# A change to a kernel

A Trainium2 kernel in raw Bass. Each change is traced through the code before it is run; then its result is given, and at the end why.

## The inputs

The reference program's inputs, by name, type and shape:

~~~text
L0_attn_x: float32 [2, 4096, 256]
L0_attn_ln1_w: float32 [256]
L0_attn_ln1_b: float32 [256]
L0_attn_Wqk: float32 [64, 256]
L0_attn_bqk: float32 [64]
L0_attn_Wv: float32 [512, 256]
L0_attn_bv: float32 [512]
L0_attn_Wg: float32 [512, 256]
L0_attn_bg: float32 [512]
L0_attn_Wo: float32 [256, 512]
L0_attn_bo: float32 [256]
L0_attn_ln2_w: float32 [256]
L0_attn_ln2_b: float32 [256]
L0_attn_gamma: float32 [4, 64]
L0_attn_beta: float32 [4, 64]
L0_attn_pos_emb: float32 [65]
L0_ffn_wg: float32 [32, 256]
L0_ffn_w1: float32 [32, 256, 256]
L0_ffn_w2: float32 [32, 256, 256]
L0_ffn_w3: float32 [32, 256, 256]
L0_ffn_sw1: float32 [256, 256]
L0_ffn_sw2: float32 [256, 256]
L0_ffn_sw3: float32 [256, 256]
~~~

## The kernel

This version passes the check below. Parts that the changes do not touch are left out, as marked.

~~~python
import concourse.bass as bass
from concourse import mybir
from contextlib import ExitStack
# ... lines 4 to 10 stand in the diff
    AX = mybir.AxisListType.X
    NT, D = x.shape
    NBATCH = 2
    S = NT // NBATCH
    H = wv_t.shape[1]
    QK = wqk_t.shape[1]
    HALF = QK // 2
    BLK = 512
    TB = BLK // P
    NB = S // BLK
    KD, KH = D // P, H // P
    E = w1.shape[0]
    TOPK = 4
    GRP, EG = 8, E // 8
    CAP = max(1, int(1.25 * NT * TOPK / E))
# ... lines 26 to 33 stand in the diff
    ZW = 512
    NPOS = pos_emb.shape[0]
    MAXREL = (NPOS - 1) // 2
    NBLK = NBATCH * NB
    NC, N0 = NT // (CH * P), NT // (CH * P)
    def dram(name, shape, dt):
        return nc.dram_tensor(name, shape, dt).ap()
    xh_d, xl_d = dram("xh_d", [NBLK, P, KD * BLK], F32R), dram("xl_d", [NBLK, P, KD * BLK], F32R)
# ... lines 42 to 48 stand in the diff
        def sb(name, shape, dt, c=ctx):
            return c.enter_context(nc.sbuf_tensor(name, shape, dt))
        def sem(name):
            return ctx.enter_context(nc.semaphore(name))
        cst = sb("cst", [P, consts.shape[1]], F32)
# ... lines 54 to 63 stand in the diff
        at = sb("at", [P, S], F32, cA)
        tri = sb("tri", [P, P], BF16, cA)
        ones_b = sb("ones_b", [P, P], BF16, cA)
        zero = sb("zero", [P, ZW], F32, cA)
        kvd, kvl = sb("kvd", [P, H], F32R, cA), sb("kvl", [P, H], F32R, cA)
# ... lines 69 to 71 left out
        wo = sb("wo", [P, KH, D], F32, cA)
        wr = sb("wr", [P, KD, E], F32, cA)
# ... lines 74 to 76 left out
        ob_r = sb("ob_r", [P, D], F32R, cA)
# ... lines 78 to 83 left out
        row_1 = sb("row_1", [P, TB, ROW], F32, cA)
        hit_all, hit_was = sb("hit_all", [P, E], F32, cA), sb("hit_was", [P, E], BF16, cA)
# ... lines 86 to 92 left out
        ob, obh, obl = sb("ob", [P, D], F32, c0), sb("obh", [P, D], F32R, c0), sb("obl", [P, D], F32R, c0)
# ... lines 94 to 100 left out
        xa = sb("xa", [P, TB, D], F32, c1)
        xn = sb("xn", [P, TB, D], F32, c1)
# ... lines 103 to 115 left out
        c2 = ExitStack()
        w2b, b2b = sb("w2b", [P, D], F32, c2), sb("b2b", [P, D], F32, c2)
        xb = sb("xb", [P, TB, D], F32, c2)
        gsb = [sb(f"gsb{i}", [P, BLK], F32, c2) for i in range(2)]
        og = sb("og", [P, KH, BLK], F32, c2)
        yo = sb("yo", [P, TB, D], F32, c2)
        yb, yn = sb("yb", [P, TB, D], F32, c2), sb("yn", [P, TB, D], F32, c2)
        x2b = sb("x2b", [P, TB, D], F32, c2)
        xft = sb("xft", [P, KD, BLK], F32, c2)
        st_1, st_2, st_3 = (sb(n, [P, TB, 6], F32, c2) for n in ("st_1", "st_2", "st_3"))
        mv_b = sb("mv_b", [P, 3 * TB, 2], F32, c2)
        sd_b, rs_b, nm_b = (sb(n, [P, 3 * TB], F32, c2) for n in ("sd_b", "rs_b", "nm_b"))
        lg = sb("lg", [P, TB, E], F32, c2)
        pr = sb("pr", [P, TB, E], F32, c2)
        mx, sm, s4, den = (sb(n, [P, TB], F32, c2) for n in ("mx", "sm", "s4", "den"))
        gs, mr_g, kneg = (sb(n, [P, TB, GRP], F32, c2) for n in ("gs", "mr_g", "kneg"))
        top_g, top_e, top_s = (sb(n, [P, TB, 8], F32, c2) for n in ("top_g", "top_e", "top_s"))
        msk, mr_e, prh = (sb(n, [P, TB, E], F32, c2) for n in ("msk", "mr_e", "prh"))
# ... lines 134 to 139 stand in the diff
        c3 = ExitStack()
        NXB = 5
        wld = sb("wld", [P, 3, KD, D], F32, c3)
        wh = [sb(f"wh{i}", [P, 3, KD, D], F32R, c3) for i in range(2)]
        wl = [sb(f"wl{i}", [P, 3, KD, D], F32R, c3) for i in range(2)]
        GC = 4
        xs = [sb(f"xs{i}", [P, CH, D], F32, c3) for i in range(GC)]
        ez = [sb(f"ez{i}", [P, CH, D], F32, c3) for i in range(GC)]
        eh = [sb(f"eh{i}", [P, KD, CH * P], F32R, c3) for i in range(2)]
        el = [sb(f"el{i}", [P, KD, CH * P], F32R, c3) for i in range(2)]
        sa = [sb(f"sa{i}", [P, KD, CH * P], F32, c3) for i in range(2)]
# ... lines 151 to 156 stand in the diff
        NF = NT // BLK
        x2r = sb("x2r", [P, NF, TB, D], F32, c3)
        yt = [sb(f"yt{i}", [P, TB, D], F32, c3) for i in range(GC)]
        yout = [sb(f"yout{i}", [P, TB, D], F32, c3) for i in range(2)]
        st_c = [sb(f"st_c{i}", [P, TB, 6], F32, c3) for i in range(2)]
        mv_c = [sb(f"mv_c{i}", [P, TB, 2], F32, c3) for i in range(2)]
# ... lines 163 to 169 stand in the diff
        ld_x, st_xh, st_xl, ld_xh = sem("ld_x"), sem("st_xh"), sem("st_xl"), sem("ld_xh")
        a_sd, a_xt, a_xh, a_u, a_ta, a_v, a_vh, a_pbh, a_kvl, a_kvd = (sem(n) for n in (
            "a_sd", "a_xt", "a_xh", "a_u", "a_ta", "a_v", "a_vh", "a_pbh", "a_kvl", "a_kvd"))
        d_stat, d_rs, d_xl, d_prod, d_head, d_pbl, d_vl, d_tab, d_at = (sem(n) for n in (
            "d_stat", "d_rs", "d_xl", "d_prod", "d_head", "d_pbl", "d_vl", "d_tab", "d_at"))
        g_xn, g_gam, g_hd = sem("g_xn"), sem("g_gam"), sem("g_hd")
        o_ln, o_rs, o_at, o_kv, d_kvs = sem("o_ln"), sem("o_rs"), sem("o_at"), sem("o_kv"), sem("d_kvs")
        p_x, p_u, p_v, p_ta, p_tb, p_kv, p_s = (sem(n) for n in (
            "p_x", "p_u", "p_v", "p_ta", "p_tb", "p_kv", "p_s"))
        ld_w2, ld_xb, st_x2 = sem("ld_w2"), sem("ld_xb"), sem("st_x2")
        st_xf, st_row = [sem(f"st_xf{i}") for i in range(NRB)], [sem(f"st_row{i}") for i in range(NRB)]
        g_w2 = sem("g_w2")
        a_gs, a_root, a_n1, a_n2, a_n3, a_yo, a_xft, a_exp = (sem(n) for n in (
            "a_gs", "a_root", "a_n1", "a_n2", "a_n3", "a_yo", "a_xft", "a_exp"))
        d_lql, d_og, d_st1, d_st2, d_st3, d_inv, d_x2, d_lg, d_hit, d_rec = (sem(n) for n in (
            "d_lql", "d_og", "d_st1", "d_st2", "d_st3", "d_inv", "d_x2", "d_lg", "d_hit", "d_rec"))
# ... lines 186 to 192 stand in the diff
        d_wl, d_el, d_hf, d_hl, d_sx = (sem(n) for n in ("d_wl", "d_el", "d_hf", "d_hl", "d_sx"))
        p_et, p_up, p_dn = sem("p_et"), sem("p_up"), sem("p_dn")
        ld_c, st_z, ld_y = ([sem(f"{n}{i}") for i in range(GC)] for n in ("ld_c", "st_z", "ld_y"))
        ld_r, st_out = sem("ld_r"), [sem("st_out0"), sem("st_out1")]
        d_cst, d_crs, a_csd, a_cn, g_out, o_c, o_cr = (sem(n) for n in ("d_cst", "d_crs", "a_csd", "a_cn", "g_out", "o_c", "o_cr"))
        block = ctx.enter_context(nc.Block())
        class Own:
            def __init__(self, eng, s, base):
                self.eng, self.s, self.base, self.n = eng, s, base, 0
            def step(self, ins):
                self.n += 1
                ins.then_inc(self.s, 1)
            def wait(self):
                self.eng.wait_ge(self.s, self.base + self.n)
        def settled(eng):
            eng.sem_inc(past[eng], 1)
        def meet(eng, name, n):
# ... lines 210 to 213 left out
            if eng in past:
                settled(eng)
        def attention(eng, name, pass_a, pass_b):
            for b in range(NBATCH):
                pass_a(b)
                meet(eng, name, b * 2 + 2)
                pass_b(b)
                meet(eng, name, b * 2 + 3)
        LAG = 4
        TAIL = ((4, 4, 4, 4), (3, 3, 3, 3))
        NTAIL = tuple(sum(t) for t in TAIL)
        def shared_of(b, m):
            i = m - NB
            first = sum(NTAIL[:b]) + sum(TAIL[b][:i])
            return list(range(first, first + TAIL[b][i])) if i >= 0 else []
        def last_shared(b):
            return sum(NTAIL[:b + 1]) - 1
# ... lines 231 to 237 left out
        def cols(m):
            return bass.ds(m * BLK, BLK)
        @block.sync
        def _(sp):
            sp.dma_start(pe_row[:, :], pos_emb.partition_broadcast(G64)).then_inc(s_pos, 16)
            for dst_, src in (
                (l1w[:, :], ln1_w), (l1b[:, :], ln1_b),
                (wraw[:, 0], wv_t.rearrange("(k p) n -> p k n", p=P)),
                (wraw[:, 1], wg_t.rearrange("(k p) n -> p k n", p=P)),
                (gbi[:, :], bg), (vb[:, :], bv.partition_broadcast(P)), (ob[:, :], bo.partition_broadcast(P)),
# ... lines 248 to 257 stand in the diff
            sp.wait_ge(s_toep, 16)
# ... lines 259 to 267 stand in the diff
                sp.dma_start(dst_[:, :, :], rows_at(x, g)).then_inc(done, 16)
            def pass_a(b):
                def next_x(g):
                    sp.wait_ge(g_xn, g)
                    load_x(xa, g, ld_x)
# ... lines 273 to 277 left out
                load_x(xa, b * NB, ld_x)
                next_x(b * NB + 1)
                store_parts(b * NB)
                def body(g, m, has_prev, ahead):
                    if ahead >= 2:
# ... lines 283 to 292 stand in the diff
                settled(sp)
            def load_w(parts):
                for j, w in enumerate(parts):
                    sp.dma_start(wld[:, j], w.rearrange("(k p) n -> p k n", p=P)).then_inc(ld_w, 16)
# ... lines 297 to 299 left out
            def store_z(n):
                sp.wait_ge(a_eo, n + 1)
                sp.dma_start(y_d[n * CH * P:(n + 1) * CH * P, :].rearrange("(p t) d -> p t d", t=CH), ez[n % GC][:, :, :]) \
                  .then_inc(st_z[n % GC], 16)
            def pass_b(b):
# ... lines 305 to 307 left out
                def body(g, m, on):
                    if on[3]:
                        sp.wait_ge(a_n3, g - 2)
                        q = (g - 3) % NRB
                        sp.dma_start(rows_at(xf_d, g - 3), rowb[q][:, :, 0:D]).then_inc(st_xf[q], 16)
# ... lines 313 to 317 left out
                    if m == NB - 1:
                        sp.wait_ge(p_lo, (b + 1) * (NB * KH))
                        load_w((sw1, sw3, sw2))
                        for n in range(shared_of(b, NB)[0], shared_of(b, NB)[0] + GC):
                            sp.wait_ge(st_xf[n // 2 % NRB], 16 * (n // 2 // NRB + 1))
                            load_c(n)
                    for n in shared_of(b, m):
                        ahead = n + GC
                        if ahead <= last_shared(b):
                            sp.wait_ge(p_et, n + 1)
                            sp.wait_ge(st_xf[ahead // 2 % NRB], 16 * (ahead // 2 // NRB + 1))
# ... lines 329 to 334 left out
                for q in range(NRB):
                    sp.wait_ge(st_xf[q], 16 * len(range(q, (b + 1) * NB, NRB)))
                if b + 1 < NBATCH:
                    for q in range(GC):
                        sp.wait_ge(st_z[q], 16 * len(range(q, NTAIL[0], GC)))
                settled(sp)
            attention(sp, "sp", pass_a, pass_b)
            for n in range(sum(NTAIL), NC):
# ... lines 343 to 353 stand in the diff
                store_z(n)
            def pair(i, first, last):
                sp.dma_start(x2r[:, i:i + 1, :, :], x2_d[i * BLK:(i + 1) * BLK, :].rearrange("(p o t) d -> p o t d", o=1, t=TB)) \
                  .then_inc(ld_r, 16)
                for c in range(2 * NCH):
                    e = i * 2 + c // NCH
                    if c % NCH == 0 and not (last and c >= NCH):
                        sp.wait_ge(d_wl, e + 3)
                        load_w((w1[e + 1, :, :], w3[e + 1, :, :], w2[e + 1, :, :]))
                    if not (last and c >= NCH):
                        sp.wait_ge(p_et, i * (2 * NCH) + (N0 + c + 1))
                        sp.wait_ge(d_sx, i * (2 * NCH) + (c + 1))
                        load_g(e + 1, c % NCH, c % NXB)
            pair(0, True, False)
            for i in range(1, E // 2 - 1):
                pair(i, False, False)
            pair(E // 2 - 1, False, True)
            def load_y(n):
                sp.dma_start(yt[n % GC][:, :, :], y_d[n * BLK:(n + 1) * BLK, :].rearrange("(p t) d -> p t d", t=TB)) \
                  .then_inc(ld_y[n % GC], 16)
            for buf in range(NXB):
                sp.wait_ge(st_eo[buf], E * NCH // NXB * 16 * CH)
# ... lines 376 to 385 left out
        @block.gpsimd
        def _(pool):
            nc.gpsimd.memset(zero[:, :], 0.0).then_inc(s_zero, 1)
            meet(pool, "pool", 1)
# ... lines 390 to 397 stand in the diff
                    pool.indirect_dma_start(
                        xe_d, bass.IndirectOffsetOnAxis(ap=dsti[q][:, j:j + 1], axis=0), rowb[q][:, j // TOPK, :], None,
                        bounds_check=NSLOT - 1, oob_is_err=False).then_inc(st_row[q], 16)
            def load_parts(g):
                pool.dma_start(xh[:, :, :], xh_d[g, :, :]).then_inc(ld_xh, 16)
                pool.dma_start(xl[:, :, :], xl_d[g, :, :]).then_inc(ld_xh, 16)
            def pass_a(b):
                def normalise(g, has_prev):
# ... lines 406 to 408 left out
                    settled(pool)
                    for t in range(TB):
                        ins = nc.gpsimd.tensor_scalar(xn[:, t, :], xa[:, t, :], rs_a[:, t:t + 1], nm_a[:, t:t + 1],
                                                      ALU.mult, ALU.add)
                    ins.then_inc(g_xn, 1)
                def heads(g, has_prev):
# ... lines 415 to 417 left out
                    nc.gpsimd.tensor_tensor(hd[:, :, :, :], u[:, :, :].unsqueeze(2).to_broadcast([P, TB, 4, QK]),
                                            gam[:, :].rearrange("p (h d) -> p h d", h=4).unsqueeze(1)
                                            .to_broadcast([P, TB, 4, QK]), ALU.mult).then_inc(g_gam, 1)
                    pool.wait_ge(g_gam, g + 1)
                    h3 = hd[:, :, :, :].rearrange("p t h d -> p t (h d)")
                    nc.gpsimd.tensor_tensor(h3, h3, bet[:, :].unsqueeze(1).to_broadcast([P, TB, 4 * QK]), ALU.add) \
# ... lines 424 to 436 left out
                settled(pool)
                load_parts(b * NB)
            def pass_b(b):
                def next_parts(g):
                    pool.wait_ge(p_g, g * KH)
                    settled(pool)
                    load_parts(g)
                def weigh_rows(g):
                    pool.wait_ge(ld_w2, b * 32 + 32)
                    pool.wait_ge(a_n1, g + 1)
                    nc.gpsimd.tensor_tensor(yb[:, :, :], yb[:, :, :], w2b[:, :].unsqueeze(1).to_broadcast([P, TB, D]),
                                            ALU.mult).then_inc(g_w2, 1)
# ... lines 449 to 459 left out
                blocks_b(b, body)
                if b + 1 < NBATCH:
                    for q in (0, 2):
                        pool.wait_ge(st_row[q], 16 * TB * TOPK * len(range(q, (b + 1) * NB - 1, NRB)))
# ... lines 464 to 469 stand in the diff
                    for q in range(GC):
                        pool.wait_ge(st_z[q], 16 * NC // GC)
                elif c % NCH == 0:
                    for q in range(NXB):
                        pool.wait_ge(st_eo[q], (i * 2 + c // NCH) * (16 * CH))
# ... lines 475 to 484 stand in the diff
                pair(i, False)
            pool.wait_ge(ld_r, 16 * NF)
            for n in range(NF):
                pool.wait_ge(a_cn, n + 1)
                if n >= 2:
                    pool.wait_ge(st_out[n % 2], 16 * (n // 2))
                settled(pool)
                nc.gpsimd.tensor_tensor(yout[n % 2][:, :, :], yt[n % GC][:, :, :], x2r[:, n, :, :], ALU.add).then_inc(g_out, 1)
        @block.scalar
        def _(act):
            for dst_, src in (
                (qraw[:, :, :], wqk_t.rearrange("(k p) n -> p k n", p=P)), (qb[:, :], bqk.partition_broadcast(P)),
                (wr[:, :, :], route_t.rearrange("(k p) n -> p k n", p=P)),
                (wo[:, :, :], wo_t.rearrange("(k p) n -> p k n", p=P)),
                (gam[:, :], gamma.partition_broadcast(P)), (bet[:, :], beta.partition_broadcast(P)),
                (cos[:, :, :], rope[0]), (sin[:, :, :], rope[1]), (tok_id[:, :], token_ids),
            ):
                act.dma_start(dst_, src).then_inc(s_loada, 16)
# ... lines 503 to 557 left out
            def split_w(e, q):
                act.wait_ge(ld_w, e * 48 + 48)
# ... lines 560 to 585 left out
            def pass_b(b):
# ... lines 587 to 611 left out
                def body(g, m, on):
# ... lines 613 to 625 left out
                    if on[3]:
                        q, ago = (g - 3) % NRB, (g - 3) // NRB
                        if ago > 0:
                            act.wait_ge(st_xf[q], ago * 16)
                            act.wait_ge(st_row[q], ago * (16 * TB * TOPK))
# ... lines 631 to 655 left out
            def weighted(c, i, first):
                buf, n = c % NXB, i * (2 * NCH) + c
                act.wait_ge(p_dn, n + (N0 + 1))
                act.wait_ge(d_sx, n + 1)
                if not (first and c < NXB):
                    act.wait_ge(st_eo[buf], (i * 2 + c // NXB) * (16 * CH))
# ... lines 662 to 704 left out
        def _(dve):
# ... lines 706 to 714 left out
            dve.wait_ge(s_pos, 16)
            M, R = G64 - 1, MAXREL
            edge = pe_row[:, R:R + 1]
            nc.vector.tensor_copy(ext[:, 0:M - R], edge.to_broadcast([G64, M - R])).then_inc(s_ext, 1)
            nc.vector.tensor_copy(ext[:, M:M + R + 1], pe_row[:, 0:R + 1]).then_inc(s_ext, 1)
            nc.vector.tensor_copy(ext[:, M + R + 1:2 * G64], edge.to_broadcast([G64, 2 * G64 - M - R - 1])).then_inc(s_ext, 1)
            nc.vector.tensor_copy(ext[:, M - R:M], pe_row[:, R:0:-1]).then_inc(s_ext, 1)
            nc.vector.memset(toep[:, :], 0.0).then_inc(s_ext, 1)
            dve.wait_ge(s_load, 16 * 8)
            dve.wait_ge(s_loada, 16 * 9)
# ... lines 725 to 729 left out
            for j, (hi, lo) in enumerate(((wvh, wvl), (wgh, wgl))):
                own.wait()
# ... lines 732 to 735 left out
                own.wait()
# ... lines 737 to 743 left out
            own.wait()
            own.step(nc.vector.tensor_tensor(vbl[:, :], vb[:, :], vbh[:, :].bitcast(F32), ALU.subtract))
            own.step(nc.vector.tensor_tensor(obl[:, :], ob[:, :], obh[:, :].bitcast(F32), ALU.subtract))
            own.wait()
# ... lines 748 to 752 left out
            dve.wait_ge(s_tl, 32)
            own.wait()
            own.step(nc.vector.tensor_tensor(bias_s[:, :], toep[:, :], off_block, ALU.add))
            meet(dve, "dve", 1)
            def stats(own_, src, st, mv, tiles, done):
# ... lines 758 to 760 left out
                own_.wait()
# ... lines 762 to 765 left out
            def inverse(own_, sd, rs, nm, mv, done):
                own_.step(nc.vector.reciprocal(rs[:, :], sd[:, :]))
                own_.wait()
                nc.vector.scalar_tensor_tensor(nm[:, :], mv[:, :, 0], -1.0, rs[:, :], ALU.mult, ALU.mult).then_inc(done, 1)
            def pass_a(b):
# ... lines 771 to 778 left out
                def x_low(g, first):
                    if not first:
                        dve.wait_ge(st_xl, g * 16)
                    for k in range(KD):
                        dve.wait_ge(a_xh, g * KD + (k + 1))
                        nc.vector.tensor_tensor(xl[:, k, :], bank[k][:, :], xh[:, k, :].bitcast(F32),
                                                ALU.subtract).then_inc(d_xl, 1)
                def rotate(g, m):
# ... lines 787 to 793 left out
                    nc.vector.tensor_tensor(prod[1][:, :, :, :], a1, s_, ALU.mult).then_inc(d_prod, 1)
# ... lines 795 to 798 left out
                def kb_low(g):
                    dve.wait_ge(a_pbh, g + 1)
                    nc.vector.tensor_tensor(pb[:, :, QK:2 * QK], hr[:, :, 3, :], pb[:, :, 0:QK].bitcast(F32),
                                            ALU.subtract).then_inc(d_pbl, 1)
# ... lines 803 to 811 left out
                def q_low(g, m):
                    dve.wait_ge(a_ta, g + 1)
                    nc.vector.tensor_tensor(lq[0:QK, cols(m)], bank[3][QK:2 * QK, :],
                                            lq[QK:2 * QK, cols(m)].bitcast(F32), ALU.subtract).then_inc(d_lql, 1)
                def scores(g, m):
                    dve.wait_ge(p_s, g + 1)
                    nc.vector.scalar_tensor_tensor(at[:, cols(m)].rearrange("p (t n) -> p t n", t=TB),
                                                   bank[5][:, :].rearrange("p (t n) -> p t n", t=TB), 1.0 / G64,
                                                   bias_s[:, :].unsqueeze(1).to_broadcast([P, TB, P]),
                                                   ALU.mult, ALU.add).then_inc(o_at, 1)
                    dve.wait_ge(o_at, g + 1)
                    nc.vector.scalar_tensor_tensor(at[:, cols(m)], at[:, cols(m)], 0.0, at[:, cols(m)], ALU.max, ALU.mult).then_inc(d_at, 1)
# ... lines 824 to 847 left out
                nc.vector.tensor_tensor(kv_sum[:, :], bank[7][0:QK, :], kv_lo[:, :], ALU.add).then_inc(d_kvs, 1)
                dve.wait_ge(d_kvs, b + 1)
                dve.wait_ge(a_kvd, b * 2 + 2)
                nc.vector.scalar_tensor_tensor(kvl[QK:2 * QK, :], kv_sum[:, :], 1.0 / S, kvd[0:QK, :].bitcast(F32),
                                               ALU.mult, ALU.subtract).then_inc(o_kv, 1)
# ... lines 853 to 857 left out
            def e_low(n, q, bk):
                dve.wait_ge(a_eh, n + 1)
                nc.vector.tensor_tensor(el[q][:, :, :], bank[bk][:, :].rearrange("p (k n) -> p k n", k=KD),
                                        eh[q][:, :, :].bitcast(F32), ALU.subtract).then_inc(d_el, 1)
            def product(n, q, bk):
                dve.wait_ge(a_sa, n + 1)
                nc.vector.tensor_tensor(hf[q][:, :, :], bank[bk][:, :].rearrange("p (k n) -> p k n", k=KD),
                                        sa[q][:, :, :], ALU.mult).then_inc(d_hf, 1)
# ... lines 866 to 874 left out
            def pass_b(b):
                nc.vector.memset(mv_b[:, :, :], 0.0)
                def gated(g, c, m, has_prev):
# ... lines 878 to 881 left out
                    nc.vector.tensor_tensor(og[:, c, :], bank[2 + c % 2][:, :], gsb[c % 2][:, :], ALU.mult).then_inc(d_og, 1)
                def wide(ap, n):
                    return ap.unsqueeze(2).to_broadcast([P, TB, n])
                def less_max(g, own_):
                    dve.wait_ge(p_lg, g + 1)
                    z = bank[6][:, 0:TB * E].rearrange("p (t e) -> p t e", t=TB)
                    own_.step(nc.vector.tensor_reduce(mx[:, :], z, AX, ALU.max))
                    own_.wait()
                    nc.vector.tensor_tensor(lg[:, :, :], z, wide(mx[:, :], E), ALU.subtract).then_inc(d_lg, 1)
                def groups(g, own_):
                    dve.wait_ge(d_lg, g + 1)
                    own_.step(nc.vector.tensor_reduce(gs[:, :, :], lg[:, :, :].rearrange("p t (a c) -> p t a c", a=GRP), AX, ALU.max))
                    own_.wait()
                    nc.vector.memset(gate_cell[:, :], 0.0)
                    best4(own_, gs, top_g, mr_g)
                    own_.step(nc.vector.tensor_scalar(kneg[:, :, :], mr_g[:, :, :], 0.5, -1.0e30, ALU.is_lt, ALU.mult))
                    own_.wait()
                    own_.step(nc.vector.tensor_tensor(msk[:, :, :].rearrange("p t (a c) -> p t a c", a=GRP),
                                                      lg[:, :, :].rearrange("p t (a c) -> p t a c", a=GRP),
                                                      kneg[:, :, :].unsqueeze(3).to_broadcast([P, TB, GRP, EG]), ALU.add))
                    own_.wait()
                    nc.vector.memset(gate_cell[:, :], 0.0)
                def best4(own_, src, val, marked):
# ... lines 905 to 907 left out
                    own_.wait()
                    own_.step(nc.vector.memset(val[:, :, TOPK:8], HUGE))
                    own_.wait()
# ... lines 911 to 914 left out
                    own_.wait()
                def experts(own_):
                    best4(own_, msk, top_e, mr_e)
                    nc.vector.tensor_scalar(hit[:, :, :], mr_e[:, :, :], 0.5, None, ALU.is_gt).then_inc(d_hit, 1)
                    assert own_.n == 10, own_.n
                def weights(g):
                    own_ = Own(dve, o_wt, g * 5)
                    q = g % NRB
                    if g >= NRB:
                        dve.wait_ge(st_row[q], (g // NRB) * (16 * TB * TOPK))
                    dve.wait_ge(a_exp, g + 1)
                    dve.wait_ge(d_hit, g + 1)
                    nc.vector.tensor_reduce(hsum[:, :], hit[:, :, :].rearrange("p t e -> p e t"), AX, ALU.add)
                    own_.step(nc.vector.tensor_reduce(sm[:, :], pr[:, :, :], AX, ALU.add))
                    own_.step(nc.vector.tensor_tensor(prh[:, :, :], pr[:, :, :], hit[:, :, :], ALU.mult))
                    own_.wait()
                    own_.step(nc.vector.tensor_reduce(s4[:, :], prh[:, :, :], AX, ALU.add))
                    own_.wait()
                    own_.step(nc.vector.scalar_tensor_tensor(den[:, :], sm[:, :], 1e-9, s4[:, :], ALU.mult, ALU.add))
                    own_.wait()
                    own_.step(nc.vector.reciprocal(den[:, :], den[:, :]))
                    own_.wait()
                    nc.vector.tensor_tensor(rowb[q][:, :, D + 1:ROW], prh[:, :, :], wide(den[:, :], E), ALU.mult)
                    nc.vector.tensor_copy(rowb[q][:, :, D:D + 1].bitcast(I32), tok_id[:, g * TB:(g + 1) * TB].unsqueeze(2))
                    assert own_.n == 5, own_.n
                def slots(g):
                    own_ = Own(dve, o_fin, g * 5)
                    q = g % NRB
                    dve.wait_ge(p_cs, g + 1)
                    n4 = bank[7][:, 0:TB * E].rearrange("p (t e) -> p t e", t=TB)
                    own_.step(nc.vector.scalar_tensor_tensor(slot[:, :, :], n4, float(CAP), slot_top.unsqueeze(1).to_broadcast([P, TB, E]),
                                                             ALU.is_lt, ALU.mult))
                    own_.wait()
                    own_.step(nc.vector.tensor_tensor(slot[:, :, :], slot[:, :, :], n4, ALU.subtract))
                    own_.step(nc.vector.tensor_tensor(hit_all[:, :], hit_all[:, :], hsum[:, :], ALU.add))
                    own_.wait()
                    nc.vector.tensor_copy(hit_was[:, :], hit_all[:, :])
                    own_.step(nc.vector.tensor_tensor(slot[:, :, :], slot[:, :, :], hit[:, :, :], ALU.mult))
                    own_.wait()
                    nc.vector.memset(gate_cell[:, :], 0.0)
                    for t in range(TB):
                        ins = nc.vector.max(top_s[:, t, :], slot[:, t, :])
                    own_.step(ins)
                    own_.wait()
# ... lines 959 to 964 stand in the diff
                                            ALU.add).then_inc(o_wb, 1)
                def add_x(g, has_prev):
                    dve.wait_ge(a_n2, g + 1)
                    dve.wait_ge(ld_xb, g * 16 + 16)
# ... lines 969 to 971 left out
                    nc.vector.tensor_tensor(x2b[:, :, :], yn[:, :, :], xb[:, :, :], ALU.add).then_inc(d_x2, 1)
                def body(g, m, on):
                    routing = Own(dve, o_rt, (g - 4) * 10)
# ... lines 975 to 987 left out
                    if on[2]:
                        dve.wait_ge(o_wb, g - 1)
                        stats(Own(dve, o_s2, g - 2), lambda t: yb[:, t, :], st_2, mv_b[:, TB:2 * TB, :], TB, d_st2)
# ... lines 991 to 994 left out
                    if on[3]:
                        dve.wait_ge(d_x2, g - 2)
                        stats(Own(dve, o_s3, g - 3), lambda t: x2b[:, t, :], st_3, mv_b[:, 2 * TB:3 * TB, :], TB, d_st3)
                    if on[1]:
                        dve.wait_ge(a_yo, g * 2)
                        stats(Own(dve, o_s1, g - 1), lambda t: yo[:, t, :], st_1, mv_b[:, 0:TB, :], TB, d_st1)
# ... lines 1001 to 1004 left out
                    if on[1] or on[2] or on[3]:
                        dve.wait_ge(a_root, g + b * 2)
                        inverse(Own(dve, o_inv, g + (b * 2 - 1)), sd_b, rs_b, nm_b, mv_b, d_inv)
# ... lines 1008 to 1010 left out
                        shared(n, b)
                    if on[4]:
                        weights(g - 4)
                    if on[2]:
# ... lines 1015 to 1020 stand in the diff
            attention(dve, "dve", pass_a, pass_b)
            e_low(sum(NTAIL), 0, 0)
            for n in range(sum(NTAIL), NC):
                e_low(n + 1, (n + 1) % 2, (n + 1) % 2)
# ... lines 1025 to 1028 left out
            def records(c, i, first):
                buf, n = c % NXB, i * (2 * NCH) + c
                dve.wait_ge(ld_xg[buf], (i * 2 + c // NXB) * 16 + 16)
                if not (first and c < NXB):
                    dve.wait_ge(st_eo[buf], (i * 2 + c // NXB) * (16 * CH))
                row = xg[buf][:, :, :].bitcast(I32)
                nc.vector.tensor_copy(sx[buf][:, :, 0:1], row[:, :, D:D + 1])
                nc.vector.tensor_copy(sx[buf][:, :, 1:2], row[:, :, bass.ds(i * 2 + (D + 1 + c // NCH), 1)]).then_inc(d_sx, 1)
            def pair(i, first, last):
                for c in range(2 * NCH):
                    n = i * (2 * NCH) + c + N0
                    if not (last and c == 2 * NCH - 1):
# ... lines 1041 to 1044 left out
                    if c % NCH == 2 and not (last and c >= NCH):
                        split_w(i * 2 + (c // NCH + 3), c // NCH)
            pair(0, True, False)
            for i in range(1, E // 2 - 1):
                pair(i, False, False)
            pair(E // 2 - 1, False, True)
            for n in range(NF):
# ... lines 1052 to 1055 left out
                stats(Own(dve, o_c, n), lambda t: yt[n % GC][:, t, :], st_c[q], mv_c[q], TB, d_cst)
                dve.wait_ge(a_csd, n + 1)
                inverse(Own(dve, o_cr, n), sd_c[q], rs_c[q], nm_c[q], mv_c[q], d_crs)
        @block.tensor
        def _(pe):
            pe.wait_ge(s_dve, 8)
            pe.wait_ge(s_load, 16 * 8)
            pe.wait_ge(s_loada, 16 * 9)
# ... lines 1064 to 1073 left out
            def three(dst_, ah, al, bh, bl, start, stop, check=False):
                kw = {"skip_group_check": True} if check else {}
                nc.tensor.matmul(dst_, ah, bh, start=start, stop=False, **kw)
                nc.tensor.matmul(dst_, ah, bl, start=False, stop=False, **kw)
                return nc.tensor.matmul(dst_, al, bh, start=False, stop=stop, **kw)
            def pass_a(b):
                def turn_x(g, first):
                    pe.wait_ge(g_xn, g + 1)
                    for k in range(KD):
                        if not first:
                            pe.wait_ge(a_v, (g - 1) * TB + (k + 3))
                        for t in range(TB):
                            ins = nc.tensor.transpose(bank[k][:, t * P:(t + 1) * P], xn[:, t, k * P:(k + 1) * P], ident)
                        ins.then_inc(p_x, 1)
                def project(dst_, t, bias, w_h, w_l):
                    nc.tensor.matmul(dst_, ones_r[:, :], bias[:, :], start=True, stop=False)
                    for k in range(KD):
                        ins = three(dst_, xh[:, k, t * P:(t + 1) * P], xl[:, k, t * P:(t + 1) * P], w_h[:, k, :], w_l[:, k, :],
                                    False, k == KD - 1)
                    return ins
                def queries(g):
                    pe.wait_ge(a_xt, g + 1)
                    for t in range(TB):
                        dst_ = bank[2][:, t * QK:(t + 1) * QK]
                        nc.tensor.matmul(dst_, ones_f, qb_f[:, :], start=True, stop=False)
                        for k in range(KD):
                            ins = nc.tensor.matmul(dst_, xta[:, k, t * P:(t + 1) * P], wq[:, k, :], start=False,
# ... lines 1101 to 1160 left out
            def down(n, q, wq, bk, free):
                pe.wait_ge(d_hl, n + 1)
                free()
                for t in range(CH):
                    for k in range(KD):
                        ins = three(bank[bk][:, t * D:(t + 1) * D], hh[q][:, k, t * P:(t + 1) * P],
# ... lines 1167 to 1185 left out
            def pass_b(b):
# ... lines 1187 to 1207 left out
                def turn_xf(g, has_prev):
# ... lines 1209 to 1213 left out
                    for k in range(KD):
                        for t in range(TB):
                            ins = nc.tensor.transpose(bank[6 + k][:, t * P:(t + 1) * P],
                                                      rowb[g % NRB][:, t, k * P:(k + 1) * P], ident)
                        ins.then_inc(p_xt, 1)
                def logits(g):
                    pe.wait_ge(a_xft, g * KD + KD)
                    for t in range(TB):
                        for k in range(KD):
                            ins = nc.tensor.matmul(bank[6][:, t * E:(t + 1) * E], xft[:, k, t * P:(t + 1) * P], wr[:, k, :],
                                                   start=(k == 0), stop=(k == KD - 1))
                    ins.then_inc(p_lg, 1)
                def wo_(g, h, has_prev):
# ... lines 1227 to 1229 left out
                    for t in (2 * h, 2 * h + 1):
                        dst_ = bank[4 + h][:, (t % 2) * D:(t % 2 + 1) * D]
                        nc.tensor.matmul(dst_, ones_r[:, :], ob_r[:, :], start=True, stop=False)
                        for k in range(KH):
                            ins = nc.tensor.matmul(dst_, og[:, k, t * P:(t + 1) * P], wo[:, k, :], start=False,
                                                   stop=(k == KH - 1))
                    ins.then_inc(p_wo, 1)
                def count(g, turned):
# ... lines 1238 to 1240 left out
                    if g > 0:
                        pe.wait_ge(d_rec, g)
                    for t in range(TB):
                        dst_ = bank[7][:, t * E:(t + 1) * E]
                        nc.tensor.matmul(dst_, ones_b[:, :], hit_was[:, :], start=True, stop=False)
# ... lines 1246 to 1251 stand in the diff
                        mix(g, 0, m, on[1])
                    if on[4]:
                        logits(g - 4)
                    if m == NB:
                        n = shared_of(b, m)[0]
# ... lines 1257 to 1282 left out
            def turn_g(c, i):
                i, c = (i + 1, c - 2 * NCH) if c >= 2 * NCH else (i, c)
                n = i * (2 * NCH) + c + N0
# ... lines 1286 to 1298 left out
            def pair(i, first, last):
                for c in range(2 * NCH):
                    n = i * (2 * NCH) + c + N0
                    if not (last and c == 2 * NCH - 1):
                        turn_g(c + 1, i)
                    if c % NCH == 0:
                        pe.wait_ge(d_wl, i * 2 + (c // NCH + 3))
                    up(n, c % 2, 1 - c // NCH, (2 + c % 2, 4 + c % 2), False)
                    m = c - 1
                    was = 0 if c == 0 else 1 - m // NCH
                    down(n - 1, m % 2, was, 6 + m % 2, lambda: pe.wait_ge(a_eo, n - 2))
            pair(0, True, False)
            for i in range(1, E // 2 - 1):
                pair(i, False, False)
            pair(E // 2 - 1, False, True)
            down(N0 + E * NCH - 1, 1, 0, 7, lambda: pe.wait_ge(a_eo, N0 + E * NCH - 2))
_OUT = (2, 4096, 256)
def kernel(L0_attn_x, L0_attn_ln1_w, L0_attn_ln1_b, L0_attn_Wqk, L0_attn_bqk, L0_attn_Wv, L0_attn_bv, L0_attn_Wg,
           L0_attn_bg, L0_attn_Wo, L0_attn_bo, L0_attn_ln2_w, L0_attn_ln2_b, L0_attn_gamma, L0_attn_beta,
           L0_attn_pos_emb, L0_ffn_wg, L0_ffn_w1, L0_ffn_w2, L0_ffn_w3, L0_ffn_sw1, L0_ffn_sw2, L0_ffn_sw3):
    import numpy as np
# ... lines 1320 to 1322 left out
    def rows(a):
        return np.ascontiguousarray(a)
    def columns(a):
        return rows(np.asarray(a).reshape(-1, 128).T)
    n, half = 4096, 32
    inv_freq = np.power(np.float32(10000.0), -(np.arange(half, dtype=np.float32) / np.float32(half)))
    angle = np.arange(n, dtype=np.float32)[:, None] * inv_freq[None, :]
    rope = np.stack([np.cos(angle), np.sin(angle)]).reshape(2, n // 128, 128, half).transpose(0, 2, 1, 3)
    p = np.arange(128)
    ident = np.eye(128, dtype=np.float32)
# ... lines 1333 to 1341 stand in the diff
        "wg_t": rows(np.asarray(L0_attn_Wg).T), "wo_t": rows(np.asarray(L0_attn_Wo).T),
        "ln1_w": columns(L0_attn_ln1_w), "ln1_b": columns(L0_attn_ln1_b),
        "bqk": rows(L0_attn_bqk), "bg": columns(L0_attn_bg),
# ... lines 1345 to 1352 stand in the diff
    nc = bacc.Bacc("TRN2", target_bir_lowering=False, num_devices=1)
    args = {k: nc.dram_tensor("in_" + k, a.shape, mybir.dt.from_np(a.dtype), kind="ExternalInput").ap()
            for k, a in arrays.items()}
    args["out"] = nc.dram_tensor("out", (8192, 256), mybir.dt.float32, kind="ExternalOutput").ap()
    build_program(nc, **args)
    r = run_bass_kernel_spmd(nc, [{"in_" + k: a for k, a in arrays.items()}], core_ids=[0])
    return r.results[0]["out"].reshape(_OUT)
~~~

## The check

Each version is built for the chip and then run in the instruction-level simulator with its race detector on. The run must end, and the outputs must be finite and agree with the reference within bounds. A version can fail by a data race, a semaphore race, a deadlock, NaN or inf, wrong values, a read of memory that it has not written, or a refusal by the build. The simulator fills memory that was never written with NaN and refuses most reads of bytes that still belong to an earlier tile. The race detector takes semaphore waits and drains, with what follows from them, as order. Queue order serves between TensorE's matmuls and transposes, except in the row-tile case below; on another engine it does not order a compute instruction's write after an earlier compute instruction's read, whatever the distance. It also counts as data races, when nothing orders them, two engines on one PSUM bank and 32-partition quadrant, reads included; two matmuls from different row tiles of one tiling mode into one bank and quadrant; and two Pool instructions in which different Q7 cores both read or both write the same 16 partitions, the cores being counted from each operand's start partition. A wait on an engine's compute instruction covers its earlier compute instructions. Most reads of SBUF or PSUM bytes last written under another tensor's name are refused, padding included.

## Change 1, to the kernel above

~~~diff
--- before.py
+++ after.py
@@ -4,7 +4,7 @@
 P = 128
 EPS = 1e-5
 def build_program(nc, x, wqk_t, wv_t, wg_t, wo_t, ln1_w, ln1_b, bqk, bg, bv, bo, ln2_w, ln2_b,
-                  gamma, beta, pos_emb, rope, consts, token_ids, blank, route_t, w1, w2, w3, sw1, sw2, sw3, out):
+                  gamma, beta, pos_emb, rope, consts, token_ids, route_t, w1, w2, w3, sw1, sw2, sw3, out):
     F32, F32R, I32, U32, BF16 = (mybir.dt.float32, mybir.dt.float32r, mybir.dt.int32,
                                  mybir.dt.uint32, mybir.dt.bfloat16)
     ALU, ACT = mybir.AluOpType, mybir.ActivationFunctionType
@@ -26,8 +26,10 @@
     ST = CAP // P
     CH = 2
     NCH = ST // CH
+    ROW = D + 1 + E
     NSLOT = E * CAP
-    ROW = blank.shape[1]
+    NONE = 1 << 20
+    FILLS = 3
     TOP = 1 << 18
     HUGE = 3.0e38
     G64 = 64
@@ -42,7 +44,7 @@
     x2_d = dram("x2_d", [NT, D], F32)
     xf_d = dram("xf_d", [NT, D], F32)
     xe_d = dram("xe_d", [NSLOT, ROW], F32)
-    y_d = dram("y_d", [NT + CAP, D], F32)
+    y_d = dram("y_d", [NT, D], F32)
     toep_d = dram("toep_d", [G64 * 2 * G64], F32)
     ctx = ExitStack()
     with ctx:
@@ -54,10 +56,16 @@
         ident = cst[:, 0:P]
         off_block = cst[:, 2 * P:3 * P]
         slot_top = cst[:, 3 * P:3 * P + E]
+        run_first = cst[:, 3 * P + E:3 * P + E + 1]
+        run_top = cst[:, 3 * P + E + 1:3 * P + 2 * E + 1]
+        edge_top = cst[:, 3 * P + 2 * E + 1:3 * P + 2 * E + 5]
+        edge_row = cst[:, 3 * P + 2 * E + 5:3 * P + 2 * E + 6]
+        edge_of = cst[:, 3 * P + 2 * E + 6:4 * P + 2 * E + 6]
         eps = sb("eps", [P, 2], F32)
         gate_cell = sb("gate_cell", [P, 1], F32)
         NRB = 3
         dsti = [sb(f"dsti{i}", [P, TB * TOPK], I32) for i in range(NRB)]
+        run_at, edge_at = sb("run_at", [P, E], I32), sb("edge_at", [P, E // 8], I32)
         tok_id = sb("tok_id", [P, NBLK * TB], I32)
         cA = ExitStack()
         vt = sb("vt", [P, NB * TB, H], F32, cA)
@@ -134,6 +142,8 @@
         slot = sb("slot", [P, TB, E], F32, c2)
         hit = sb("hit", [P, TB, E], BF16, c2)
         hsum = sb("hsum", [P, E], F32, c2)
+        run_v, edge_m = sb("run_v", [P, E], F32, c2), sb("edge_m", [P, E // 8, E], F32, c2)
+        edge_n, edge_v = sb("edge_n", [P, E // 8], F32, c2), sb("edge_v", [P, E // 8], F32, c2)
         rowb = [sb("row_0", [P, TB, ROW], F32, c2), row_1, sb("row_2", [P, TB, ROW], F32, c2)]
         c2.close()
         cA.close()
@@ -151,6 +161,7 @@
         hf = [sb(f"hf{i}", [P, KD, CH * P], F32, c3) for i in range(2)]
         hh = [sb(f"hh{i}", [P, KD, CH * P], F32R, c3) for i in range(2)]
         hl = [sb(f"hl{i}", [P, KD, CH * P], F32R, c3) for i in range(2)]
+        blank = sb("blank", [P, ST, ROW], F32, c3)
         xg = [sb(f"xg{i}", [P, CH, ROW], F32, c3) for i in range(NXB)]
         sx = [sb(f"sx{i}", [P, CH, 2], I32, c3) for i in range(NXB)]
         eo = [sb(f"eo{i}", [P, CH, D], F32, c3) for i in range(NXB)]
@@ -163,7 +174,7 @@
         sd_c, rs_c, nm_c = ([sb(f"{n}{i}", [P, TB], F32, c3) for i in range(2)] for n in ("sd_c", "rs_c", "nm_c"))
         c3.close()
         bank = [ctx.enter_context(nc.psum_tensor(f"bank{i}", [P, 512], F32)) for i in range(8)]
-        s_load, s_loada, s_dump, s_pos, s_ext, s_toep, s_tl, s_clear = (sem(n) for n in ("s_load", "s_loada", "s_dump", "s_pos", "s_ext", "s_toep", "s_tl", "s_clear"))
+        s_load, s_loada, s_pos, s_ext, s_toep, s_tl = (sem(n) for n in ("s_load", "s_loada", "s_pos", "s_ext", "s_toep", "s_tl"))
         s_dve, s_act, s_pe, s_zero = sem("s_dve"), sem("s_act"), sem("s_pe"), sem("s_zero")
         ph = {n: sem(f"ph_{n}") for n in ("sp", "act", "dve", "pe", "pool")}
         past = {nc.sync: sem("past_sp"), nc.gpsimd: sem("past_pool")}
@@ -186,7 +197,8 @@
         o_s1, o_s2, o_s3, o_inv, o_wb, o_rt, o_wt, o_fin = (sem(n) for n in (
             "o_s1", "o_s2", "o_s3", "o_inv", "o_wb", "o_rt", "o_wt", "o_fin"))
         p_g, p_lo, p_wo, p_xt, p_lg, p_cs = (sem(n) for n in ("p_g", "p_lo", "p_wo", "p_xt", "p_lg", "p_cs"))
-        ld_w = sem("ld_w")
+        ld_w, s_blank, d_fill, o_fill, st_edge = (sem(n) for n in ("ld_w", "s_blank", "d_fill", "o_fill", "st_edge"))
+        st_fill = [sem(f"st_fill{i}") for i in range(FILLS + 1)]
         ld_xg = [sem(f"ld_xg{i}") for i in range(NXB)]
         st_eo = [sem(f"st_eo{i}") for i in range(NXB)]
         a_wh, a_eh, a_sa, a_hh, a_eo = (sem(n) for n in ("a_wh", "a_eh", "a_sa", "a_hh", "a_eo"))
@@ -248,10 +260,6 @@
                 (cst[:, :], consts),
             ):
                 sp.dma_start(dst_, src).then_inc(s_load, 16)
-            sp.wait_ge(s_zero, 1)
-            dump = y_d[NT:NT + CAP, :].rearrange("(n p r) d -> n p (r d)", p=P, r=ZW // D)
-            for n in range(dump.shape[0]):
-                sp.dma_start(dump[n, :, :], zero[:, :]).then_inc(s_dump, 16)
             sp.wait_ge(s_ext, 5)
             W = 2 * G64 - 1
             sp.dma_start(toep_d[0:G64 * W].rearrange("(a c) -> a c", c=W), ext[:, 0:W]).then_inc(s_toep, 16)
@@ -259,9 +267,7 @@
             src = toep_d[G64 - 1:G64 - 1 + G64 * (W - 1)].rearrange("(a c) -> a c", c=W - 1)[:, 0:G64]
             for q in range(2):
                 sp.dma_start(toep[q * G64:(q + 1) * G64, q * G64:(q + 1) * G64], src).then_inc(s_tl, 16)
-            sp.wait_ge(s_dump, 16 * dump.shape[0])
             meet(sp, "sp", 1)
-            clears = E // NB
             def rows_at(t, g):
                 return t[g * BLK:(g + 1) * BLK, :].rearrange("(t p) d -> p t d", p=P)
             def load_x(dst_, g, done):
@@ -283,10 +289,6 @@
                         next_x(g + 2)
                     if ahead >= 1:
                         store_parts(g + 1)
-                    if b == 0:
-                        for e in range(m * clears, (m + 1) * clears):
-                            sp.dma_start(xe_d[e * CAP:(e + 1) * CAP, :].rearrange("(p s) r -> p (s r)", p=P),
-                                         blank.rearrange("(p s) r -> p (s r)", p=P)).then_inc(s_clear, 16)
                 blocks_a(b, body)
                 for s in (st_xh, st_xl):
                     sp.wait_ge(s, (b + 1) * (16 * NB))
@@ -343,11 +345,11 @@
                 load_c(n)
             load_w((w1[0], w3[0], w2[0]))
             def load_g(e, c, buf):
+                if c % NCH == 0:
+                    sp.wait_ge(st_fill[e % (FILLS + 1)], e // (FILLS + 1) * 16 + 16)
                 slots = xe_d[e * CAP:(e + 1) * CAP, :].rearrange("(p s) r -> p s r", p=P)
                 s0 = (c % NCH) * CH
                 sp.dma_start(xg[buf][:, :, :], slots[:, s0:s0 + CH, :]).then_inc(ld_xg[buf], 16)
-            for q in range(NRB):
-                sp.wait_ge(st_row[q], 16 * TB * TOPK * len(range(q, NBLK, NRB)))
             for c in range(NXB):
                 load_g(0, c, c)
             for n in range(sum(NTAIL), NC):
@@ -390,8 +392,6 @@
             def scatter(g, half):
                 q, HJ = g % NRB, TB * TOPK // 2
                 if half == 0:
-                    if g == 0:
-                        pool.wait_ge(s_clear, 16 * E)
                     pool.wait_ge(d_rec, g + 1)
                     settled(pool)
                 for j in range(half * HJ, (half + 1) * HJ):
@@ -464,6 +464,25 @@
             attention(pool, "pool", pass_a, pass_b)
             scatter(NBLK - 1, 0)
             scatter(NBLK - 1, 1)
+            runs = xe_d.rearrange("(n s) r -> n (s r)", s=ST)
+            def fill(e):
+                pool.indirect_dma_start(runs, bass.IndirectOffsetOnAxis(ap=run_at[:, e:e + 1], axis=0),
+                                        blank[:, :, :].rearrange("p s r -> p (s r)"), None,
+                                        bounds_check=NSLOT // ST - 1, oob_is_err=False).then_inc(st_fill[e % (FILLS + 1)], 16)
+            nc.gpsimd.memset(blank[:, :, :], 0.0).then_inc(s_blank, 1)
+            pool.wait_ge(s_blank, 1)
+            nc.gpsimd.memset(blank[:, :, D:D + 1].bitcast(I32), NONE).then_inc(s_blank, 1)
+            pool.wait_ge(s_blank, 2)
+            pool.wait_ge(d_fill, 1)
+            for q in range(NRB):
+                pool.wait_ge(st_row[q], 16 * TB * TOPK * len(range(q, NBLK, NRB)))
+            settled(pool)
+            for k in range(E // 8):
+                pool.indirect_dma_start(xe_d, bass.IndirectOffsetOnAxis(ap=edge_at[:, k:k + 1], axis=0), blank[:, 0, :], None,
+                                        bounds_check=NSLOT - 1, oob_is_err=False).then_inc(st_edge, 16)
+            pool.wait_ge(st_edge, 16 * (E // 8))
+            for e in range(FILLS):
+                fill(e)
             def put(c, i, first):
                 buf = c % NXB
                 if first and c == 0:
@@ -475,10 +494,12 @@
                 pool.wait_ge(a_eo, i * (2 * NCH) + (N0 + c + 1))
                 for t in range(CH):
                     pool.indirect_dma_start(y_d, bass.IndirectOffsetOnAxis(ap=sx[buf][:, t, 0:1], axis=0),
-                                            eo[buf][:, t, :], None, bounds_check=NT + CAP - 1, oob_is_err=True,
+                                            eo[buf][:, t, :], None, bounds_check=NT - 1, oob_is_err=False,
                                             compute_op=ALU.add).then_inc(st_eo[buf], 16)
             def pair(i, first):
                 for c in range(2 * NCH):
+                    if c % NCH == 0 and i * 2 + c // NCH + FILLS < E:
+                        fill(i * 2 + c // NCH + FILLS)
                     put(c, i, first)
             pair(0, True)
             for i in range(1, E // 2):
@@ -959,6 +980,22 @@
                     nc.vector.tensor_scalar(dsti[q][:, :].rearrange("p (t k) -> p t k", t=TB), top_s[:, :, 0:TOPK], -1.0, float(TOP),
                                             ALU.mult, ALU.add).then_inc(d_rec, 1)
                     assert own_.n == 5, own_.n
+                def empties():
+                    own_ = Own(dve, o_fill, 0)
+                    total = bank[7][:, TB * E:(TB + 1) * E]
+                    wide_of = edge_of.rearrange("p (k e) -> p k e", k=E // 8)
+                    own_.step(nc.vector.scalar_tensor_tensor(run_v[:, :], total, run_first, run_top, ALU.is_le, ALU.mult))
+                    own_.step(nc.vector.tensor_tensor(edge_m[:, :, :], wide_of, total.unsqueeze(1).to_broadcast([P, E // 8, E]), ALU.mult))
+                    own_.wait()
+                    nc.vector.tensor_scalar(run_at[:, :], run_v[:, :], -1.0, float(TOP), ALU.mult, ALU.add)
+                    own_.step(nc.vector.tensor_reduce(edge_n[:, :], edge_m[:, :, :], AX, ALU.add))
+                    own_.wait()
+                    own_.step(nc.vector.tensor_tensor(edge_v[:, :], edge_top, edge_n[:, :], ALU.subtract))
+                    own_.step(nc.vector.tensor_scalar(edge_n[:, :], edge_n[:, :], edge_row, float(CAP), ALU.add, ALU.is_lt))
+                    own_.wait()
+                    own_.step(nc.vector.tensor_tensor(edge_v[:, :], edge_v[:, :], edge_n[:, :], ALU.mult))
+                    own_.wait()
+                    nc.vector.tensor_scalar(edge_at[:, :], edge_v[:, :], -1.0, float(TOP), ALU.mult, ALU.add).then_inc(d_fill, 1)
                 def add_bias(g):
                     dve.wait_ge(g_w2, g + 1)
                     nc.vector.tensor_tensor(yb[:, :, :], yb[:, :, :], b2b[:, :].unsqueeze(1).to_broadcast([P, TB, D]),
@@ -1015,6 +1052,8 @@
                         add_x(g - 2, on[3])
                     if on[4]:
                         slots(g - 4)
+                    if g - 4 == NBLK - 1:
+                        empties()
                     for n in shared_of(b, m)[3:]:
                         shared(n, b)
                 blocks_b(b, body)
@@ -1246,6 +1285,11 @@
                         for s in range(t):
                             nc.tensor.matmul(dst_, ones_b[:, :], hit[:, s, :], start=False, stop=False)
                         ins = nc.tensor.matmul(dst_, tri[:, :], hit[:, t, :], start=False, stop=True)
+                    if g == NBLK - 1:
+                        dst_ = bank[7][:, TB * E:(TB + 1) * E]
+                        nc.tensor.matmul(dst_, ones_b[:, :], hit_was[:, :], start=True, stop=False)
+                        for t in range(TB):
+                            ins = nc.tensor.matmul(dst_, ones_b[:, :], hit[:, t, :], start=False, stop=(t == TB - 1))
                     ins.then_inc(p_cs, 1)
                 def body(g, m, on):
                     if on[0]:
@@ -1333,9 +1377,14 @@
     before = (p[:, None] < p[None, :]).astype(np.float32)
     off_block = np.where(p[:, None] // 64 == p[None, :] // 64, 0.0, -1e30).astype(np.float32)
     slot_top = np.broadcast_to(262144 - 1280 * np.arange(32, dtype=np.float32), (128, 32))
+    e = np.arange(32)
+    run_first = 10.0 * p[:, None]
+    run_top = 262144 - (128 * e[None, :] + p[:, None])
+    edge_row = p[:, None] % 16
+    edge_e = 8 * np.arange(4)[None, :] + p[:, None] // 16
+    edge_top = 262144 - 1280 * edge_e - edge_row
+    edge_of = (e[None, None, :] == edge_e[:, :, None]).reshape(128, 128)
     token_ids = (np.arange(64)[None, :] * 128 + p[:, None]).astype(np.int32)
-    blank = np.zeros((1280, 289), np.int32)
-    blank[:, 256] = 8192 + np.arange(1280)
     arrays = {
         "x": rows(np.asarray(L0_attn_x).reshape(8192, 256)),
         "wqk_t": rows(np.asarray(L0_attn_Wqk).T), "wv_t": rows(np.asarray(L0_attn_Wv).T),
@@ -1345,8 +1394,9 @@
         "bv": rows(L0_attn_bv), "bo": rows(L0_attn_bo),
         "ln2_w": rows(L0_attn_ln2_w), "ln2_b": rows(L0_attn_ln2_b),
         "gamma": rows(np.asarray(L0_attn_gamma).reshape(-1)), "beta": rows(np.asarray(L0_attn_beta).reshape(-1)), "pos_emb": rows(L0_attn_pos_emb),
-        "rope": rows(rope), "consts": rows(np.concatenate([ident, before, off_block, slot_top], 1)),
-        "token_ids": token_ids, "blank": blank.view(np.float32), "route_t": rows(np.asarray(L0_ffn_wg).T),
+        "rope": rows(rope), "consts": rows(np.concatenate([ident, before, off_block, slot_top, run_first, run_top, edge_top, edge_row, edge_of],
+                                                                   1).astype(np.float32)),
+        "token_ids": token_ids, "route_t": rows(np.asarray(L0_ffn_wg).T),
         "w1": rows(L0_ffn_w1), "w2": rows(L0_ffn_w2), "w3": rows(L0_ffn_w3),
         "sw1": rows(L0_ffn_sw1), "sw2": rows(L0_ffn_sw2), "sw3": rows(L0_ffn_sw3),
     }
~~~

### Trace

1. The hunks, in order.
   - The signature drops `blank`. `ROW = D + 1 + E`, `NONE` and `FILLS = 3` are new.
   - `y_d` shrinks to `[NT, D]`.
   - `cst` gains `run_first`, `run_top`, `edge_top`, `edge_row` and `edge_of`. Persistent `run_at` and `edge_at` are added.
   - `run_v`, `edge_m`, `edge_n` and `edge_v` join `c2`. SBUF `blank` joins `c3`.
   - `s_dump` and `s_clear` go. `s_blank`, `d_fill`, `o_fill`, `st_edge` and `st_fill[4]` come.
   - SP loses the dump stores, the clears and the `st_row` waits. `load_g` waits on `st_fill`.
   - Pool loses the `s_clear` wait. It gains the two blank memsets, the edge scatters and `fill`. `put` uses bound `NT - 1` and skips out-of-range rows.
   - DVE gains `empties()`. PE gains a `total` group in bank 7, columns 128 to 159.
   - The host builds the new constants.

2. Constants: NT=8192, D=256, E=32, CAP=1280, ST=10, NCH=5, NBLK=16, TB=4, ROW=256+1+32=289, which equals the removed blank's width. `consts` width is 3*128+32+1+32+4+1+128=582. The last slice starts at 384+64+6=454 and ends at 512+64+6=582. The widths and concatenation order match.

3. Do the run indices cover the empty slots? Run p of expert e holds rows 1280e+10p to +9, index 128e+p. `run_v` is `run_top` where total <= 10p, so `run_at` = 262144 - (262144-128e-p) = 128e+p. Otherwise it is 262144, above bound 4095, and skipped. With total=1013, runs p>=102 are blanked (rows 1020 on). With total>=1280 no run is.

4. Does the partial run get filled? Partition p, column k serves expert 8k+p//16 and row offset p%16. The index is 1280e+total+offset, when total+offset < 1280. For total=1013 this covers 1013 to 1028, so 1013 to 1019 are covered and the overlap with later runs holds the same bytes. `pool.wait_ge(st_edge, 16 * (E // 8))`, 64, precedes the first `fill`. Every row later loaded is written by a scatter, an edge or a run.

5. Is `total` complete? PE adds `ones_b` times `hit_was`, then the four `hit` tiles of block 15. DVE next changes `hit_was` in `slots(15)`, after `p_cs` reaches 16. The new group's `start=True` clears bank 7's written-bits but not its data, and the four `n4` groups are already finished; the Trainium skill's PSUM page says only bits are cleared. The final `p_cs` increment is on the last new matmul. The value is right.

6. Does `blank` land on bytes still being scattered? `c3` before it: `wld` 6144, `wh`/`wl` 24576, `xs`/`ez` 16384, then `eh`, `el`, `sa`, `hf`, `hh`, `hl` 4096 each, giving 71680. `blank` takes 11560, to 83240. `kv_sum` is added from a full 512-column bank, so H=512: `vt` spans 0 to 65536, `at` to 81920, `tri` and `ones_b` to 82432, `zero` to 84480. `blank` overlaps `at`, `tri`, `ones_b` and `zero`, all finished by the meet after `pass_b(1)`. The last scatter reads `row_0`, in `c2` far beyond; `row_1` lies past 84480 too. No live row is overwritten. The `c3` total stays near 196 KB, with more than 10 KB left.

7. Who writes `blank`, and in what order? The memset of 0.0 increments `s_blank` to 1. Pool waits, the column memset takes it to 2, and Pool waits again before any DMA. `d_fill` covers `run_at` and `edge_at`, since its last instruction covers earlier Vector ones.

8. Could a `load_g` precede old scatters? Pool waits for `st_row[q]` at 256 times 6, 5, 5, then issues edges and fills. `load_g(0,0,0)` waits `st_fill[0] >= 16`, which follows all of these. `xg` buffers therefore also follow the row reads.

9. Could reuse of `st_fill` confuse a wait? `fill(j+3)` is issued at expert j and shares its semaphore with `fill(j-1)`. For j=1, `fill(4)` takes `st_fill[0]` from 16 to 32. It follows `put` of expert 0, which waits on `a_eo` and hence on `load_g(0)` having passed. For j=28, `fill(31)` uses `st_fill[3]` after expert 27 is done; j=29 issues none. The waits are separated.

10. Are the `put` bounds sound? A blank record carries 1048576, beyond 8191, so its accumulate is skipped and `y_d` needs no spare rows. Both initial dump stores and their `s_dump` wait left together. The integer memset goes through an I32 view of a 4-byte column.

11. Now `empties()` on DVE. Instruction by instruction: `run_v` (n=1), `edge_m` (n=2), wait 2; `run_at`; `edge_n` reduced (n=3), wait 3. Then
   `own_.step(nc.vector.tensor_tensor(edge_v[:, :], edge_top, edge_n[:, :], ALU.subtract))` (n=4),
   `own_.step(nc.vector.tensor_scalar(edge_n[:, :], edge_n[:, :], edge_row, float(CAP), ALU.add, ALU.is_lt))` (n=5),
   then `own_.wait()` for 5.

12. Is anything between those two? The first reads `edge_n` and the second overwrites the same 16 bytes per partition. `step` only increments; `wait` alone waits. The wait for 3 precedes both and the wait for 5 follows both. No drain or other-engine handshake stands between. By the check's rule, queue order on DVE does not order a write after an earlier read. The per-instruction pipeline flush is not credited: the Trainium skill's VectorE page calls it a start-to-start gap, not a visibility fence.

13. Do neighbouring in-place updates have the same gap? In `slots`, `slot` minus `n4` is preceded by `own_.wait()`, and so is its multiply by `hit`. In `weights`, the in-place reciprocal of `den` follows a wait. The added `edge_v` multiply also follows one. Only the `edge_n` overwrite has an unfenced previous reader.

14. Is that path executed? `if g - 4 == NBLK - 1: empties()` fires at g=19, once, independent of data. Both accesses cover all 128 partitions and the same four columns.

15. Weighing: slot arithmetic, bounds, semaphore counts and space all hold on the printed lines. The DRAM fills ahead of the loads touch different experts' rows. The remaining fault is the write to `edge_n` right after its unwaited read, present on every schedule because nothing orders the pair. The forecast is a data race reported on `edge_n` in the Vector engine's queue.

Verdict before the run: it fails with a data race (chance of passing: 6 in 100).

### Result

The version passed the check.

## Why change 1 passed

A near version failed with a semaphore race:

~~~text
SemaphoreRace: SP (I-442) waits for semaphore $201 st_fill >= 16, which can be met by Pool (I-2296) (incremented it to 16) and also by Pool (I-2305) (incremented it to 64): on hardware the wait may pass after either.
~~~

From that version to this one (the hunks that bear on the fault; 6 others are left out):

~~~diff
--- before.py
+++ after.py
@@ -28,7 +28,7 @@
     NCH = ST // CH
     ROW = D + 1 + E
-    STR = CAP + 16
-    NSLOT = E * STR
+    NSLOT = E * CAP
     NONE = 1 << 20
+    FILLS = 3
     TOP = 1 << 18
     HUGE = 3.0e38
@@ -193,5 +198,6 @@
             "o_s1", "o_s2", "o_s3", "o_inv", "o_wb", "o_rt", "o_wt", "o_fin"))
         p_g, p_lo, p_wo, p_xt, p_lg, p_cs = (sem(n) for n in ("p_g", "p_lo", "p_wo", "p_xt", "p_lg", "p_cs"))
-        ld_w, s_blank, d_fill, o_fill, st_fill = (sem(n) for n in ("ld_w", "s_blank", "d_fill", "o_fill", "st_fill"))
+        ld_w, s_blank, d_fill, o_fill, st_edge = (sem(n) for n in ("ld_w", "s_blank", "d_fill", "o_fill", "st_edge"))
+        st_fill = [sem(f"st_fill{i}") for i in range(FILLS + 1)]
         ld_xg = [sem(f"ld_xg{i}") for i in range(NXB)]
         st_eo = [sem(f"st_eo{i}") for i in range(NXB)]
@@ -342,6 +347,6 @@
             def load_g(e, c, buf):
                 if c % NCH == 0:
-                    sp.wait_ge(st_fill, 16 * e + 16)
-                slots = xe_d[e * STR:e * STR + CAP, :].rearrange("(p s) r -> p s r", p=P)
+                    sp.wait_ge(st_fill[e % (FILLS + 1)], e // (FILLS + 1) * 16 + 16)
+                slots = xe_d[e * CAP:(e + 1) * CAP, :].rearrange("(p s) r -> p s r", p=P)
                 s0 = (c % NCH) * CH
                 sp.dma_start(xg[buf][:, :, :], slots[:, s0:s0 + CH, :]).then_inc(ld_xg[buf], 16)
@@ -460,9 +465,9 @@
             scatter(NBLK - 1, 0)
             scatter(NBLK - 1, 1)
-            cells = xe_d.rearrange("n r -> (n r)").unsqueeze(1)
+            runs = xe_d.rearrange("(n s) r -> n (s r)", s=ST)
             def fill(e):
-                pool.indirect_dma_start(cells, bass.IndirectOffsetOnAxis(ap=fill_at[:, e:e + 1], axis=0),
+                pool.indirect_dma_start(runs, bass.IndirectOffsetOnAxis(ap=run_at[:, e:e + 1], axis=0),
                                         blank[:, :, :].rearrange("p s r -> p (s r)"), None,
-                                        bounds_check=(NSLOT - ST) * ROW, oob_is_err=False).then_inc(st_fill, 16)
+                                        bounds_check=NSLOT // ST - 1, oob_is_err=False).then_inc(st_fill[e % (FILLS + 1)], 16)
             nc.gpsimd.memset(blank[:, :, :], 0.0).then_inc(s_blank, 1)
             pool.wait_ge(s_blank, 1)
@@ -975,13 +984,17 @@
                     own_ = Own(dve, o_fill, 0)
                     total = bank[7][:, TB * E:(TB + 1) * E]
-                    own_.step(nc.vector.tensor_scalar(fill_n[:, :], total, tenth, None, ALU.add))
-                    own_.wait()
-                    own_.step(nc.vector.scalar_tensor_tensor(fill_v[:, :], fill_n[:, :], -1.0, slot_top, ALU.mult, ALU.add))
-                    own_.wait()
-                    own_.step(nc.vector.scalar_tensor_tensor(fill_v[:, :], fill_n[:, :], float(CAP), fill_v[:, :], ALU.is_lt, ALU.mult))
-                    own_.wait()
-                    own_.step(nc.vector.tensor_scalar(fill_v[:, :], fill_v[:, :], -1.0, float(TOP), ALU.mult, ALU.add))
-                    own_.wait()
-                    nc.vector.tensor_scalar(fill_at[:, :], fill_v[:, :], float(ROW), None, ALU.mult).then_inc(d_fill, 1)
+                    wide_of = edge_of.rearrange("p (k e) -> p k e", k=E // 8)
+                    own_.step(nc.vector.scalar_tensor_tensor(run_v[:, :], total, run_first, run_top, ALU.is_le, ALU.mult))
+                    own_.step(nc.vector.tensor_tensor(edge_m[:, :, :], wide_of, total.unsqueeze(1).to_broadcast([P, E // 8, E]), ALU.mult))
+                    own_.wait()
+                    nc.vector.tensor_scalar(run_at[:, :], run_v[:, :], -1.0, float(TOP), ALU.mult, ALU.add)
+                    own_.step(nc.vector.tensor_reduce(edge_n[:, :], edge_m[:, :, :], AX, ALU.add))
+                    own_.wait()
+                    own_.step(nc.vector.tensor_tensor(edge_v[:, :], edge_top, edge_n[:, :], ALU.subtract))
+                    own_.step(nc.vector.tensor_scalar(edge_n[:, :], edge_n[:, :], edge_row, float(CAP), ALU.add, ALU.is_lt))
+                    own_.wait()
+                    own_.step(nc.vector.tensor_tensor(edge_v[:, :], edge_v[:, :], edge_n[:, :], ALU.mult))
+                    own_.wait()
+                    nc.vector.tensor_scalar(edge_at[:, :], edge_v[:, :], -1.0, float(TOP), ALU.mult, ALU.add).then_inc(d_fill, 1)
                 def add_bias(g):
                     dve.wait_ge(g_w2, g + 1)
~~~

The easiest place to break is the count on the fill semaphores. Each `fill` is an indirect DMA. Three are issued before the expert loop, and `fill(3)` is issued before the first `put`, so four can be in flight.

The near version put them all on one `st_fill`, with SP waiting `16 * e + 16`. The message says the wait for 16 can be met by I-2296 (to 16) and by I-2305 (to 64). Those values make them likely `fill(0)` and `fill(3)`.

The deciding rule is behind the message: an increment that a wait did not count must be ordered after the wait or after the increments that it counted. The Trainium skill's DMA page gives the chip side: DMAs in flight sharing one semaphore can fill the count before the first has landed, hence one semaphore per in-flight slot.

Here `st_fill[e % (FILLS + 1)]` supplies four. The first reuse is `fill(4)` on `st_fill[0]`, going from 16 to 32. Pool issues it after the puts of expert 0, each behind `pool.wait_ge(a_eo, ...)`. Those results need SP to have passed its wait for 16. SP then waits `e // (FILLS + 1) * 16 + 16`, which is 32 for e=4 and 128 for e=31.

The trace in hindsight. Steps 12 and 15 went wrong. They made a certain race of the read of `edge_n` in `edge_v = edge_top - edge_n` and the in-place `tensor_scalar(edge_n[:, :], edge_n[:, :], edge_row, ...)` after it. The code does lack a wait between the two, and the stated check says queue order does not order such a write, yet the run reported nothing. The printed material does not explain that difference, and the pass does not settle the pair on a chip.

Step 12 also leaned on the VectorE page's visibility warning. Its measurements concern a read after a write; the same page says the next op starts after the pipe empties, but that one not held starts earlier.

Step 9 examined the right place and its counts hold, though it did not name the four fills in flight as the danger. That closed the risk the near version shows.

To carry over. When DMAs are issued ahead of a wait that counts only some of them, count how many can be in flight, give each its own semaphore, and check that a reuse is ordered after the earlier wait or after the increments which that wait counted.
